# A change to a kernel

A Trainium2 kernel in raw Bass. Each change is traced through the code before it is run; then its result is given, and at the end why.

## The inputs

From the reference program:

~~~python
kernel_name = 'mk_cond_resid_d2_seqx_r2_a05498'
_drawn_inputs = setup_inputs
def setup_inputs(seed: int=0):
    np.random.seed(seed)
    _w = jnp.asarray
    def _rec_inputs():
        import jax
        import jax.numpy as jnp
        _rk = jax.random.key(seed)
        x = -0.000125 + 0.9999 * jax.random.normal(jax.random.fold_in(_rk, 1), (32, 128, 512), jnp.float32)
        _lenS = 128 - jax.random.randint(jax.random.fold_in(_rk, 7), (32,), 0, max(1, 128 // 4) + 1, jnp.int32)
        _lenS2 = 128 - jax.random.randint(jax.random.fold_in(_rk, 8), (32,), 0, max(1, 128 // 4) + 1, jnp.int32)
        cond_1024 = -0.00493535 + 1.00056 * jax.random.normal(jax.random.fold_in(_rk, 11), (32, 512), jnp.float32)
        return (x, cond_1024)
    x, cond_1024 = _rec_inputs()
    def _L0_cond_setup():
        import jax, jax.numpy as jnp
        import numpy as np
        N, T, D, H = (64, 256, 512, 512)
        key = jax.random.key(seed)
        k1, k2, k3, k4 = jax.random.split(key, 4)
        x = jax.random.normal(k1, (N, T, D), dtype=jnp.float32)
        h0 = jax.random.normal(k2, (N, H), dtype=jnp.float32)
        Wx = jax.random.normal(k3, (D, H), dtype=jnp.float32) / np.sqrt(D)
        Wh = jax.random.normal(k4, (H, H), dtype=jnp.float32) / np.sqrt(H)
        b = jnp.zeros((H,), dtype=jnp.float32)
        return {'x': x, 'h0': h0, 'Wx': Wx, 'Wh': Wh, 'b': b}
    _L0_cond_all = _L0_cond_setup()
    _L0_cond_in = {k: v for k, v in _L0_cond_all.items() if k in ('Wx', 'Wh', 'b')}
    del _L0_cond_all
    def _L1_cond_setup():
        import jax, jax.numpy as jnp
        import numpy as np
        import math
        N, T, D, H = (64, 256, 512, 512)
        key = jax.random.key(seed)
        k1, k2, k3, k4 = jax.random.split(key, 4)
        x = jax.random.normal(k1, (N, T, D), dtype=jnp.float32)
        h0 = jax.random.normal(k2, (N, H), dtype=jnp.float32)
        Wx = jax.random.normal(k3, (D, 4 * H), dtype=jnp.float32) / math.sqrt(D)
        Wh = jax.random.normal(k4, (H, 4 * H), dtype=jnp.float32) / math.sqrt(H)
        b = jnp.zeros((4 * H,), dtype=jnp.float32)
        return {'x': x, 'h0': h0, 'Wx': Wx, 'Wh': Wh, 'b': b}
    _L1_cond_all = _L1_cond_setup()
    _L1_cond_in = {k: v for k, v in _L1_cond_all.items() if k in ('Wx', 'Wh', 'b')}
    del _L1_cond_all
    return {'x': x, 'cond_1024': cond_1024, 'L0_cond_Wx': _L0_cond_in['Wx'], 'L0_cond_Wh': _L0_cond_in['Wh'], 'L0_cond_b': _L0_cond_in['b'], 'L1_cond_Wx': _L1_cond_in['Wx'], 'L1_cond_Wh': _L1_cond_in['Wh'], 'L1_cond_b': _L1_cond_in['b']}
def setup_inputs(seed=0):
    import zlib
    import numpy as np
    out = dict(_drawn_inputs(seed))
    spreads = {'L0_cond_b': (0.0, 0.1), 'L1_cond_b': (0.0, 0.295)}
    factors = {}
    for name, (base, spread) in spreads.items():
        noise = np.random.default_rng([zlib.crc32(name.encode()), seed]).standard_normal(out[name].shape)
        drawn = base * np.exp(spread * noise) if base else spread * noise
        out[name] = jnp.asarray(drawn.astype(out[name].dtype))
    for name, factor in factors.items():
        out[name] = (out[name] * factor).astype(out[name].dtype)
    return out
~~~

## The kernel

This version passes the check below. Parts that the changes do not touch are left out, as marked.

~~~python
from contextlib import ExitStack
import concourse.bass as bass
from concourse import mybir
ALU = mybir.AluOpType
ACT = mybir.ActivationFunctionType
F32 = mybir.dt.float32
F32R = mybir.dt.float32r
F16 = mybir.dt.float16
I32 = mybir.dt.int32
P = 128
TG = 4
DMA = 16
LAG = 6
# ... lines 14 to 19 stand in the diff
    J = H // P
    G = WhL.shape[1] // H
    GH = G * H
    GU = G * P
    NG = T // TG
    assert D == H and B * J == P and TG * B == P and J == TG and GU == 512 and B == 32
    ctx = ExitStack()
    with ctx:
        def sb(name, shape, dt=F32):
            return ctx.enter_context(nc.sbuf_tensor(name, shape, dt))
        def bank(name):
            return ctx.enter_context(nc.psum_tensor(name, [P, 512], F32))
        def sem(name):
            return ctx.enter_context(nc.semaphore(name))
        whl_raw = [sb(f"whl_raw{k}", [P, GH]) for k in range(J)]
        wxl_raw = [sb(f"wxl_raw{k}", [P, GH]) for k in range(J)]
        whl = [[sb(f"whl_hi{k}", [P, GH], F16) for k in range(J)], [sb(f"whl_lo{k}", [P, GH], F16) for k in range(J)]]
        wxl = [[sb(f"wxl_hi{k}", [P, GH], F16) for k in range(J)], [sb(f"wxl_lo{k}", [P, GH], F16) for k in range(J)]]
        wxr_hi = sb("wxr_hi", [P, J, H], F32R)
        wxr_lo = sb("wxr_lo", [P, J, H], F32R)
        whr = sb("whr", [P, J, H])
        wxr_raw = wxl_raw[J - 1]
        bias_l = sb("bias_l", [P, GU])
        bias_r = sb("bias_r", [P, P])
        xb = [sb(f"xb{i}", [P, TG, P]) for i in range(NX)]
        xT = sb("xT", [P, J, TG, B])
        xT_hi = [sb(f"xT_hi{i}", [P, J, P], F32R) for i in range(2)]
        xT_lo = [sb(f"xT_lo{i}", [P, J, P], F32R) for i in range(2)]
        yT = [sb(f"yT{i}", [P, J, TG, B]) for i in range(2)]
        yT_hi = [sb(f"yT_hi{i}", [P, J, TG, B], F16) for i in range(2)]
        yT_lo = [sb(f"yT_lo{i}", [P, J, TG, B], F16) for i in range(2)]
        xr = [sb(f"xr{i}", [P, TG, P]) for i in range(2)]
        h0n = sb("h0n", [P, P])
        h0T = sb("h0T", [P, P])
        pre_r = sb("pre_r", [P, P])
        h_r = [sb(f"h_r{i}", [P, P]) for i in range(2)]
        hT_r = sb("hT_r", [P, J, B])
# ... lines 57 to 61 left out
        tanh_c = sb("tanh_c", [P, P])
        h_l = [sb(f"h_l{i}", [P, P]) for i in range(2)]
        h_hi = sb("h_hi", [P, P], F16)
        h_lo = sb("h_lo", [P, P], F16)
# ... lines 66 to 72 stand in the diff
        ones = sb("ones", [P, P])
        w_peak = sb("w_peak", [P, 2])
        w_power = sb("w_power", [P, 2])
        w_inverse = sb("w_inverse", [P, 2])
        w_scale = sb("w_scale", [P, 2])
        w_unit = sb("w_unit", [P, 1])
        g_bound = sb("g_bound", [P, NG])
        g_power = sb("g_power", [P, NG])
# ... lines 81 to 92 stand in the diff
        s_bias_r = sem("bias_r_loaded")
        s_bias_l = sem("bias_l_loaded")
        s_whl = [sem(f"whl_loaded{k}") for k in range(J)]
# ... lines 96 to 108 left out
        peaks_all = sem("peaks_of_all_partitions")
        w_step = [sem("whl_scale_step"), sem("wxl_scale_step")]
        w_high = [sem("whl_high"), sem("wxl_high")]
        w_split = [sem("whl_split"), sem("wxl_split")]
        x_turned = sem("x_turned")
        x_high = sem("x_high")
        x_split = sem("x_split")
        x_peaked = sem("x_peaked")
        scale_step = sem("scale_step")
        xr_mm = sem("xr_product")
        xr_out = sem("xr_row_out")
        xr_done = sem("xr_row_done")
        rnn_mm = sem("rnn_product")
# ... lines 122 to 127 stand in the diff
        y_split = sem("y_split")
        xl_mm = sem("xl_product")
        lstm_mm = sem("lstm_product")
# ... lines 131 to 142 left out
        FIRST, END = -9, T + LAG
        WXR_AT = -6
        MAX_AT = {0: [0], 1: [1], 2: [2], 3: [3], 5: [4], 6: [5, 6], 7: [7]}
        SCALE_AT = {OF_H: 4, OF_X: 8}
        W_HIGH_AT = {4: [(OF_H, 0)], 5: [(OF_H, 1)], 6: [(OF_H, 2)], 7: [(OF_H, 3)],
                     9: [(OF_X, 0), (OF_X, 1)], 10: [(OF_X, 2)], 11: [(OF_X, 3)]}
        W_LOW_AT = {5: [(OF_H, 0)], 8: [(OF_H, 1), (OF_H, 2)], 9: [(OF_H, 3)],
# ... lines 150 to 161 stand in the diff
            if value > 0:
                eng.wait_ge(s, value)
        def group(step):
            return step // TG, step % TG
        def sliced_dram(t, first):
            v = t.rearrange("b t (j u) -> j b t u", j=J)
            return [v[j, :, first:first + TG, :] for j in range(J)]
        def chunk_rows(w, k):
            return w.rearrange("(p k) n -> k p n", k=J)[k]
        def by_chunk(v):
# ... lines 172 to 177 stand in the diff
        def load_x(eng, g):
            for j, src in enumerate(sliced_dram(x, g * TG)):
                eng.dma_start(xb[g % NX][quarter(j), :, :], src).then_inc(x_in[g % NX], DMA)
        @block.sync
        def _(sp):
            def load_chunk(dst, w, k, loaded):
                sp.dma_start(dst, chunk_rows(w, k)).then_inc(loaded, DMA)
            load_x(sp, 0)
            for k in range(J):
                load_chunk(wxr_raw[:, k * H:(k + 1) * H], WxR, k, s_wxr[k])
            sp.dma_start(h0n[:, :], h0.rearrange("b (j u) -> j b u", j=J)).then_inc(s_h0, DMA)
            for k in range(J):
                load_chunk(whr[:, k, :], WhR, k, s_whr)
            sp.dma_start(bias_r[:, :], bass.AP(tensor=bR.tensor, offset=0, ap=[[P, J], [0, B], [1, P]])).then_inc(s_bias_r, DMA)
            load_x(sp, 1)
            load_chunk(whl_raw[0][:, :], WhL, 0, s_whl[0])
            load_x(sp, 2)
            load_chunk(whl_raw[1][:, :], WhL, 1, s_whl[1])
            load_chunk(whl_raw[2][:, :], WhL, 2, s_whl[2])
            load_chunk(whl_raw[3][:, :], WhL, 3, s_whl[3])
            load_chunk(wxl_raw[0][:, :], WxL, 0, s_wxl[0])
            load_chunk(wxl_raw[1][:, :], WxL, 1, s_wxl[1])
            load_x(sp, 3)
            load_chunk(wxl_raw[2][:, :], WxL, 2, s_wxl[2])
            sp.wait_ge(wxr_split, J)
            load_chunk(wxl_raw[3][:, :], WxL, 3, s_wxl[3])
            for j in range(J):
                sp.dma_start(bias_l[quarter(j), :].rearrange("p (g u) -> p g u", g=G),
                             bass.AP(tensor=bL.tensor, offset=j * P, ap=[[0, B], [H, G], [1, P]])).then_inc(s_bias_l, DMA)
            for g in range(4, NX):
                load_x(sp, g)
            for g in range(NG):
# ... lines 210 to 215 stand in the diff
            sp.wait_ge(stored, DMA * J * NG)
        @block.gpsimd
        def _(pool):
# ... lines 219 to 223 left out
            def add_out(s):
                g, t = group(s)
                pool.wait_ge(lstm_h, s + 1)
                nc.gpsimd.tensor_tensor(xb[g % NX][:, t, :], xb[g % NX][:, t, :], h_l[s % 2][:, :], ALU.add).then_inc(out_done, 1)
            def add_y(r):
                g, t = group(r)
                if t == 0:
                    x_loaded(pool, g)
                    pool.wait_ge(x_turned, g + 1)
                    pool.wait_ge(x_peaked, g + 1)
                pool.wait_ge(rnn_h, r + 1)
                nc.gpsimd.tensor_tensor(xb[g % NX][:, t, :], xb[g % NX][:, t, :], h_r[r % 2][:, :], ALU.add).then_inc(y_done, 1)
            def add_bias(r):
                g, t = group(r)
                if r == 0:
# ... lines 239 to 251 stand in the diff
            def split_wxr(k):
                act.wait_ge(s_wxr[k], DMA)
                nc.scalar.activation(wxr_hi[:, k, :], wxr_raw[:, k * H:(k + 1) * H], ACT.Copy).then_inc(wxr_high, 1)
            def x_hi(g):
# ... lines 256 to 265 stand in the diff
                                     scale=g_scale[:, OF_X, g:g + 1]).then_inc(y_high, 1)
            def row_out(r):
                g, t = group(r)
                act.wait_ge(xr_mm, g + 1)
                wait(act, rnn_pre, r - 2 * TG + 1)
                for j in range(J):
                    done = nc.scalar.activation(xr[g % 2][quarter(j), t, :], ps_xr[g % 2][quarter(t), j * P:(j + 1) * P], ACT.Copy)
                done.then_inc(xr_out, 1)
            def weight_high(of, k):
# ... lines 275 to 280 stand in the diff
                act.wait_ge(lstm_pre, 2 * s + 2)
                nc.scalar.activation(gates[:, 3 * P:GU], pre_l[:, 3 * P:GU], ACT.Tanh).then_inc(lstm_act, 1)
                nc.scalar.activation(gates[:, 2 * P:3 * P], pre_l[:, 2 * P:3 * P], ACT.Sigmoid).then_inc(lstm_act, 1)
# ... lines 284 to 286 left out
            def rnn_tanh(r):
                act.wait_ge(rnn_pre, r + 1)
                wait(act, y_done, r - 1)
                nc.scalar.activation(h_r[r % 2][:, :], pre_r[:, :], ACT.Tanh).then_inc(rnn_h, 1)
            for k in range(FIRST, END):
                n, t = k // TG, k % TG
# ... lines 293 to 313 stand in the diff
            def start_state():
                dve.wait_ge(s_h0, DMA)
                nc.vector.transpose(hT_r[:, :, :], by_chunk(h0n[:, :])).then_inc(rnn_hT, 1)
                nc.vector.transpose(h0T[:, :].rearrange("p (k b) -> p k b", k=J), by_chunk(h0n[:, :])).then_inc(h0_turned, 1)
            def split_wxr(k):
                dve.wait_ge(wxr_high, k + 1)
                nc.vector.tensor_tensor(wxr_lo[:, k, :], wxr_raw[:, k * H:(k + 1) * H], wxr_hi[:, k, :].bitcast(F32),
# ... lines 321 to 335 stand in the diff
                                        mybir.AxisListType.X, ALU.max, apply_absolute_value=True).then_inc(x_peaked, 1)
            def turn_y(g):
                dve.wait_ge(y_done, TG * (g + 1))
                wait(dve, xl_mm, min(TG * (g - 1), S0))
                wait(dve, y_split, g - 1 - G0)
                nc.vector.transpose(yT[g % 2][:, :, :, :].rearrange("p k t b -> p t k b"),
                                    xb[g % NX][:, :, :].rearrange("p t (l k) -> p t k l", k=J)).then_inc(y_turned, 1)
            def y_lo(g):
                dve.wait_ge(y_high, g - G0 + 1)
                nc.vector.scalar_tensor_tensor(out=yT_lo[g % 2][:, :, :, :].rearrange("p k t b -> p (k t b)"),
                                               in0=yT[g % 2][:, :, :, :].rearrange("p k t b -> p (k t b)"),
                                               scalar=g_scale[:, OF_X, g:g + 1],
                                               in1=yT_hi[g % 2][:, :, :, :].rearrange("p k t b -> p (k t b)"),
                                               op0=ALU.mult, op1=ALU.subtract).then_inc(y_split, 1)
            def spread(exchange, n):
                dve.wait_ge(peaks_T, exchange + 1)
                nc.vector.tensor_reduce(peak_col[0:n, :], ps_pk[0:n, 0:P], mybir.AxisListType.X, ALU.max).then_inc(peaks_col, 1)
                dve.wait_ge(peaks_col, exchange + 1)
                if exchange == 0:
                    dve.wait_ge(ident_done, 1)
                nc.vector.tensor_scalar(peak_diag[0:n, 0:n], ident[0:n, 0:n], peak_col[0:n, :], None, ALU.mult).then_inc(peaks_diag, 1)
            def weight_scale(of):
                col, done = slice(of, of + 1), w_step[of]
                dve.wait_ge(peaks_all, EXCHANGE[of] + 1)
                nc.vector.tensor_reduce(w_peak[:, col], ps_pk[:, P:P + J], mybir.AxisListType.X, ALU.max).then_inc(done, 1)
                dve.wait_ge(done, 1)
                nc.vector.tensor_scalar(w_peak[:, col], w_peak[:, col], 2.0 ** -60, None, ALU.max).then_inc(done, 1)
                dve.wait_ge(done, 2)
                nc.vector.tensor_scalar(w_power[:, col].bitcast(I32), w_peak[:, col].bitcast(I32), 0x7F800000, None,
                                        ALU.bitwise_and).then_inc(done, 1)
                dve.wait_ge(done, 3)
                nc.vector.tensor_scalar(w_inverse[:, col], w_power[:, col], 2.0 ** -14, None, ALU.mult).then_inc(done, 1)
                dve.wait_ge(done, 4)
                nc.vector.reciprocal(w_scale[:, col], w_inverse[:, col]).then_inc(done, 1)
                dve.wait_ge(done, 5)
                if of == OF_X:
                    dve.wait_ge(w_step[OF_H], W_STEPS)
# ... lines 373 to 392 stand in the diff
                                               in1=split[of][0][k][:, :], op0=ALU.mult, op1=ALU.subtract).then_inc(w_split[of], 1)
            def weight_peak(i):
                of, k = i // J, i % J
                dve.wait_ge((s_whl, s_wxl)[of][k], DMA)
                nc.vector.tensor_reduce(peaks[:, i:i + 1], raw[of][k][:, :], mybir.AxisListType.X, ALU.max,
                                        apply_absolute_value=True).then_inc(w_peaked, 1)
            def cell(s):
                g, t = group(s)
                if s == 0:
                    dve.wait_ge(s_bias_l, DMA * J)
                dve.wait_ge(lstm_mm, s + 1)
                for half in (0, 1):
                    cols = slice(half * 2 * P, (half + 1) * 2 * P)
                    nc.vector.scalar_tensor_tensor(out=pre_l[:, cols], in0=ps_l[s % 2][:, cols],
                                                   scalar=1.0 if s < S0 else unscale[:, g:g + 1],
                                                   in1=bias_l[:, cols], op0=ALU.mult, op1=ALU.add).then_inc(lstm_pre, 1)
# ... lines 409 to 411 left out
                wait(dve, lstm_c, s)
                nc.vector.tensor_tensor(fc[:, :], gates[:, P:2 * P], c[:, :], ALU.mult).then_inc(lstm_fc, 1)
# ... lines 414 to 417 left out
            def hidden(s):
                n = s + 2 - S0
                dve.wait_ge(lstm_act, 4 * s + 4)
                if 0 < n and s + 1 < T:
                    g = (s + 1) // TG
                    factor = g_scale[:, OF_H, g:g + 1]
                    if n == 1:
                        dve.wait_ge(scale_step, X_STEPS)
                    wait(dve, lstm_hT_hi, n - 1)
                    nc.vector.scalar_tensor_tensor(out=h_hi[:, :], in0=gates[:, 2 * P:3 * P], scalar=factor, in1=tanh_c[:, :],
                                                   op0=ALU.mult, op1=ALU.mult).then_inc(lstm_hi, 1)
                    dve.wait_ge(lstm_hi, n)
                    nc.vector.transpose(hT_hi[:, :, :], by_chunk(h_hi[:, :])).then_inc(lstm_hT_hi, 1)
                wait(dve, out_done, s - 1)
                nc.vector.tensor_tensor(h_l[s % 2][:, :], gates[:, 2 * P:3 * P], tanh_c[:, :], ALU.mult).then_inc(lstm_h, 1)
# ... lines 433 to 435 left out
                elif s + 1 < T:
                    wait(dve, lstm_hT_lo, n - 1)
                    nc.vector.scalar_tensor_tensor(out=h_lo[:, :], in0=h_l[s % 2][:, :], scalar=factor, in1=h_hi[:, :],
                                                   op0=ALU.mult, op1=ALU.subtract).then_inc(lstm_lo, 1)
                    dve.wait_ge(lstm_lo, n)
                    nc.vector.transpose(hT_lo[:, :, :], by_chunk(h_lo[:, :])).then_inc(lstm_hT_lo, 1)
            def rnn_add(r):
                g, t = group(r)
# ... lines 444 to 472 stand in the diff
                for of, chunk in W_LOW_AT.get(k, []):
                    weight_low(of, chunk)
# ... lines 475 to 493 stand in the diff
                    start_state()
        @block.tensor
        def _(pe):
            def gate_slice(w, j):
                return w[:, :].rearrange("p (g j u) -> p j g u", j=J, u=P)[:, j, :, :]
            def recurrent_l(s):
                if s == 0:
                    pe.wait_ge(h0_turned, 1)
                elif s < S0:
                    pe.wait_ge(lstm_hT, s)
                if s < S0:
                    for k in range(J):
                        for j in range(J):
                            h_part = h0T[:, k * B:(k + 1) * B] if s == 0 else hT_l[:, k, :]
                            last = nc.tensor.matmul(ps_l[s % 2][quarter(j), :], h_part, gate_slice(whl_raw[k], j),
                                                    start=False, stop=(k == J - 1))
                    last.then_inc(lstm_mm, 1)
                    return
                if s == S0:
                    pe.wait_ge(w_split[OF_H], J)
                pe.wait_ge(lstm_hT_hi, s + 1 - S0)
                for h_part, w_part in ((0, 0), (0, 1), (1, 0)):
                    if h_part == 1:
                        pe.wait_ge(lstm_hT_lo, s + 1 - S0)
                    for k in range(J):
                        for j in range(J):
                            last = nc.tensor.matmul(ps_l[s % 2][quarter(j), :], (hT_hi, hT_lo)[h_part][:, k, :],
# ... lines 521 to 523 left out
            def recurrent_r(r):
# ... lines 525 to 527 left out
                for k in range(J):
                    for j in range(J):
                        last = nc.tensor.matmul(ps_r[quarter(j), 0:P], hT_r[:, k, :], whr[:, k, j * P:(j + 1) * P],
                                                start=(k == 0), stop=(k == J - 1))
                last.then_inc(rnn_mm, 1)
            def product_l(s):
                g, t = group(s)
                wait(pe, lstm_pre, 2 * (s - 1))
                if s < S0:
                    if t == 0:
                        pe.wait_ge(y_turned, g + 1)
                    for k in range(J):
# ... lines 540 to 542 left out
                        for j in range(J):
                            last = nc.tensor.matmul(ps_l[s % 2][quarter(j), :], yT[g % 2][:, k, t, :], gate_slice(wxl_raw[k], j),
# ... lines 545 to 549 left out
                if t == 0:
                    pe.wait_ge(y_split, g - G0 + 1)
                for y_part, w_part in ((0, 0), (0, 1), (1, 0)):
                    for k in range(J):
                        for j in range(J):
                            last = nc.tensor.matmul(ps_l[s % 2][quarter(j), :], (yT_hi, yT_lo)[y_part][g % 2][:, k, t, :],
                                                    gate_slice(wxl[w_part][k], j), start=(y_part == w_part == 0 and k == 0),
                                                    stop=False)
                last.then_inc(xl_mm, 1)
            def product_r(g, first, last):
                if first == 0:
                    pe.wait_ge(x_split, g + 1)
                    wait(pe, xr_out, TG * (g - 1))
                ps = ps_xr[g % 2][:, :]
                for k in range(first, last):
                    if g == 0:
                        pe.wait_ge(wxr_split, k + 1)
                    hi, lo = xT_hi[g % 2][:, k, :], xT_lo[g % 2][:, k, :]
                    nc.tensor.matmul(ps, hi, wxr_hi[:, k, :], start=(k == 0), stop=False)
                    nc.tensor.matmul(ps, hi, wxr_lo[:, k, :], start=False, stop=False)
# ... lines 570 to 575 stand in the diff
                nc.tensor.matmul(ps_pk[0:cols.stop - cols.start, 0:P], peaks[:, cols], ident[:, :], start=True,
                                 stop=True).then_inc(peaks_T, 1)
            def spread_peaks(exchange, n):
                if exchange == 0:
                    pe.wait_ge(ones_done, 1)
                pe.wait_ge(peaks_diag, exchange + 1)
                nc.tensor.matmul(ps_pk[:, P:P + n], ones[0:n, :], peak_diag[0:n, 0:n], start=True, stop=True).then_inc(peaks_all, 1)
            for k in range(FIRST, END):
# ... lines 584 to 615 stand in the diff
    import concourse.bacc as bacc
    from concourse.bass_utils import run_bass_kernel_spmd
    nc = bacc.Bacc("TRN2", target_bir_lowering=False, num_devices=1)
# ... lines 619 to 628 left out
~~~

## The check

Each version is built for the chip and then run in the instruction-level simulator with its race detector on. The run must end, and the outputs must be finite and agree with the reference within bounds. A version can fail by a data race, a semaphore race, a deadlock, NaN or inf, wrong values, a read of memory that it has not written, or a refusal by the build. The simulator fills memory that was never written with NaN and refuses most reads of bytes that still belong to an earlier tile.

## Change 1, to the kernel above

~~~diff
--- before.py
+++ after.py
@@ -14,6 +14,8 @@
 NX = 8
 S0 = 8
 G0 = S0 // TG
+R0 = 24
+RG = R0 // TG
 def rnn_lstm_kernel(nc, x, h0, WxR, WhR, bR, WxL, WhL, bL, out):
     B, T, D = x.shape
     H = WhR.shape[0]
@@ -66,7 +68,7 @@
         hT_l = sb("hT_l", [P, J, B])
         hT_hi = sb("hT_hi", [P, J, B], F16)
         hT_lo = sb("hT_lo", [P, J, B], F16)
-        peaks = sb("peaks", [P, 8 + NG])
+        peaks = sb("peaks", [P, 10 + NG])
         peak_col = sb("peak_col", [P, 1])
         peak_diag = sb("peak_diag", [P, 8])
         ident = sb("ident", [P, P])
@@ -81,12 +83,29 @@
         unscale = sb("unscale", [P, NG])
         g_inverse = sb("g_inverse", [P, 2, NG])
         g_scale = sb("g_scale", [P, 2, NG])
+        r_peak = sb("r_peak", [P, 2])
+        r_power = sb("r_power", [P, 2])
+        r_inverse = sb("r_inverse", [P, 2])
+        r_scale = sb("r_scale", [P, 2])
+        r_unit = sb("r_unit", [P, 1])
+        unscale_r = sb("unscale_r", [P, NG])
+        g_inverse_r = sb("g_inverse_r", [P, 2, NG])
+        g_scale_r = sb("g_scale_r", [P, 2, NG])
         OF_H, OF_X = 0, 1
         X_PEAK = 8
+        R_PEAK = 8 + NG
+        wxr_again = wxl_raw[0]
+        halves_r = [[whl_raw[of][:, :].bitcast(F16)[:, part * GH:(part + 1) * GH] for part in (0, 1)] for of in (0, 1)]
+        xT_late = wxl_raw[1][:, 0:J * TG * B].rearrange("p (k t b) -> p k t b", k=J, t=TG)
+        hT_r_hi, hT_r_lo = [wxl_raw[2][:, i * P:(i + 1) * P].bitcast(F16)[:, 0:J * B].rearrange("p (k b) -> p k b", k=J)
+                            for i in (0, 1)]
+        x16 = [[wxl_raw[3][:, (2 * part + i) * 2 * P:(2 * part + i + 1) * 2 * P].bitcast(F16).rearrange("p (k m) -> p k m", k=J)
+                for i in range(2)] for part in (0, 1)]
         ps_l = [bank("ps_l0"), bank("ps_l1")]
         ps_r = bank("ps_r")
         ps_xr = [bank("ps_xr0"), bank("ps_xr1")]
         ps_pk = bank("ps_pk")
+        ps_r16 = [bank("ps_r16_0"), bank("ps_r16_1")]
         s_h0 = sem("h0_loaded")
         s_wxr = [sem(f"wxr_loaded{k}") for k in range(J)]
         s_whr = sem("whr_loaded")
@@ -122,6 +141,20 @@
         rnn_pre = sem("rnn_preactivation")
         rnn_h = sem("rnn_h")
         rnn_hT = sem("rnn_h_turned")
+        s_wxr_again = sem("wxr_loaded_again")
+        r_peaked = sem("rnn_weights_peaked")
+        r_step = sem("rnn_weight_scale_step")
+        r_scale_step = sem("rnn_scale_step")
+        r_high = sem("rnn_weights_high")
+        r_split = sem("rnn_weights_split")
+        x16_high = sem("x16_high")
+        x16_split = sem("x16_split")
+        x16_mm = sem("x16_product")
+        r16_out = sem("rnn_other_half_out")
+        r16_sum = sem("rnn_other_half_with_bias")
+        rnn_hi = sem("rnn_hT_high")
+        rnn_lo = sem("rnn_hT_low")
+        yT_done = sem("yT_step")
         y_done = sem("y_step")
         y_turned = sem("y_turned")
         y_high = sem("y_high")
@@ -150,12 +183,23 @@
                     10: [(OF_X, 0), (OF_X, 1)], 11: [(OF_X, 2)], 12: [(OF_X, 3)]}
         HALVES_AT = {1: (1, 0), 2: (1, 1), 3: (2, 0), 4: (2, 1)}
         W_STEPS = 5
-        XG = 2
-        XM = (NG - G0) // XG
-        X_PEAKS_AT = 10
         X_STEPS = 6
+        R_STEPS = 5
+        RX_STEPS = 4
+        BATCHES = [(G0, 2)] + [(g, 4) for g in range(4, NG, 4)]
+        BATCH_AT = [10, 17] + [TG * g - 4 for g, _ in BATCHES[2:]]
+        R_SCALE_AT = 18
+        R_PEAK_AT = {13: OF_H, 16: OF_X}
+        R_HIGH_AT = {20: OF_H, 21: OF_X}
+        R_LOW_AT = {21: OF_H, 22: OF_X}
+        PEAK_AT = {-5: 0, 1: 1, 3: 2, 7: 3, 11: 4, 13: 5, 14: 6, 15: 7, 18: 8}
+        PEAK_AT.update({4 * g - 17: g for g in range(9, NG)})
         EXCHANGE = {OF_H: 0, OF_X: 1}
-        EXCHANGE_X = 2
+        EXCHANGE_R = 4
+        def exchange_x(i):
+            return i + 2 if i < 2 else i + 3
+        def batch_of(g):
+            return 0 if g < 4 else g // 4
         raw = [whl_raw, wxl_raw]
         split = [whl, wxl]
         def wait(eng, s, value):
@@ -172,6 +216,11 @@
             return v.rearrange("p (l k) -> p k l", k=J)
         def quarter(j):
             return slice(j * B, (j + 1) * B)
+        def xT_of(g):
+            return xT_late if g >= RG and g % 2 == 1 else xT
+        def weights_free(eng):
+            eng.wait_ge(xl_mm, S0)
+            eng.wait_ge(w_split[OF_X], J)
         def x_loaded(eng, g):
             eng.wait_ge(x_in[g % NX], DMA * J * (g // NX + 1))
         block = ctx.enter_context(nc.Block())
@@ -210,6 +259,9 @@
                 sp.wait_ge(out_done, TG * (g + 1))
                 for j, dst in enumerate(sliced_dram(out, g * TG)):
                     sp.dma_start(dst, xb[g % NX][quarter(j), :, :]).then_inc(stored, DMA)
+                if g == 1:
+                    weights_free(sp)
+                    sp.dma_start(wxr_again[:, :], WxR.rearrange("(p k) n -> p (k n)", k=J)).then_inc(s_wxr_again, DMA)
                 if g + NX < NG:
                     sp.wait_ge(stored, DMA * J * (g + 1))
                     load_x(sp, g + NX)
@@ -239,13 +291,25 @@
                     pool.wait_ge(s_bias_r, DMA)
                 pool.wait_ge(xr_out, r + 1)
                 nc.gpsimd.tensor_tensor(xr[g % 2][:, t, :], xr[g % 2][:, t, :], bias_r[:, :], ALU.add).then_inc(xr_done, 1)
+            def add_bias_r16(r):
+                pool.wait_ge(r16_out, r - R0 + 1)
+                nc.gpsimd.tensor_tensor(xr[r % 2][:, 0, :], xr[r % 2][:, 0, :], bias_r[:, :], ALU.add).then_inc(r16_sum, 1)
+            def add_yT(r):
+                g, t = group(r)
+                if t == 0:
+                    pool.wait_ge(x_turned, g + 1)
+                    wait(pool, y_split, g - 1 - G0)
+                pool.wait_ge(rnn_hT, r + 2)
+                nc.gpsimd.tensor_tensor(yT[g % 2][:, :, t, :], xT_of(g)[:, :, t, :], hT_r[:, :, :], ALU.add).then_inc(yT_done, 1)
             for k in range(FIRST, END):
-                n, t = k // TG, k % TG
                 if 0 <= k - LAG < T:
                     add_out(k - LAG)
+                if R0 <= k < T:
+                    add_bias_r16(k)
+                    add_yT(k)
                 if 0 <= k < T:
                     add_y(k)
-                if 0 <= k + 2 < T:
+                if 0 <= k + 2 < R0:
                     add_bias(k + 2)
         @block.scalar
         def _(act):
@@ -256,10 +320,21 @@
                 act.wait_ge(x_turned, g + 1)
                 wait(act, xr_mm, g - 1)
                 nc.scalar.activation(xT_hi[g % 2][:, :, :].rearrange("p k m -> p (k m)"),
-                                     xT[:, :, :, :].rearrange("p k t b -> p (k t b)"), ACT.Copy).then_inc(x_high, 1)
+                                     xT_of(g)[:, :, :, :].rearrange("p k t b -> p (k t b)"), ACT.Copy).then_inc(x_high, 1)
+            def x16_hi(g):
+                act.wait_ge(x_turned, g + 1)
+                act.wait_ge(r_scale_step, RX_STEPS * batch_of(g))
+                if g == RG:
+                    weights_free(act)
+                wait(act, x16_mm, TG * (g - 1) - R0)
+                nc.scalar.activation(x16[0][g % 2], xT_of(g)[:, :, :, :].rearrange("p k t b -> p k (t b)"), ACT.Copy,
+                                     scale=g_scale_r[:, OF_X, g:g + 1]).then_inc(x16_high, 1)
             def y_hi(g):
-                act.wait_ge(y_turned, g + 1)
-                act.wait_ge(scale_step, X_STEPS * ((g - G0) // XG + 1))
+                if g < RG:
+                    act.wait_ge(y_turned, g + 1)
+                else:
+                    act.wait_ge(yT_done, TG * (g + 1) - R0)
+                act.wait_ge(scale_step, X_STEPS * (batch_of(g) + 1))
                 wait(act, xl_mm, TG * (g - 1))
                 nc.scalar.activation(yT_hi[g % 2][:, :, :, :].rearrange("p k t b -> p (k t b)"),
                                      yT[g % 2][:, :, :, :].rearrange("p k t b -> p (k t b)"), ACT.Copy,
@@ -275,6 +350,27 @@
                 act.wait_ge(w_step[of], W_STEPS)
                 nc.scalar.activation(split[of][0][k][:, :], raw[of][k][:, :], ACT.Copy,
                                      scale=w_scale[:, of:of + 1]).then_inc(w_high[of], 1)
+            def rnn_weight_high(of):
+                act.wait_ge(r_step, R_STEPS)
+                act.wait_ge(lstm_mm, S0)
+                act.wait_ge(w_split[OF_H], J)
+                src = wxr_again[:, :] if of == OF_X else whr[:, :, :].rearrange("p k n -> p (k n)")
+                nc.scalar.activation(halves_r[of][0], src, ACT.Copy, scale=r_scale[:, of:of + 1]).then_inc(r_high, 1)
+            def other_half_out(r):
+                g, t = group(r)
+                act.wait_ge(rnn_mm, r + 1)
+                act.wait_ge(rnn_pre, r - 1)
+                nc.scalar.activation(xr[r % 2][0:64, 0, :], ps_r16[r % 2][64:128, 0:P], ACT.Copy, scale=unscale_r[64:128, g:g + 1])
+                nc.scalar.activation(xr[r % 2][64:128, 0, :], ps_r16[r % 2][0:64, P:2 * P], ACT.Copy,
+                                     scale=unscale_r[0:64, g:g + 1]).then_inc(r16_out, 1)
+            def rnn_h_hi(r):
+                g = (r + 1) // TG
+                act.wait_ge(rnn_hT, r + 2)
+                act.wait_ge(rnn_mm, r + 1)
+                if r == R0 - 1:
+                    weights_free(act)
+                act.wait_ge(r_scale_step, RX_STEPS * batch_of(g))
+                nc.scalar.activation(hT_r_hi[:, :, :], hT_r[:, :, :], ACT.Copy, scale=g_scale_r[:, OF_H, g:g + 1]).then_inc(rnn_hi, 1)
             def gate_values(s):
                 act.wait_ge(lstm_pre, 2 * s + 1)
                 nc.scalar.activation(gates[:, 0:2 * P], pre_l[:, 0:2 * P], ACT.Sigmoid).then_inc(lstm_act, 1)
@@ -293,21 +389,31 @@
                 if 0 <= k - LAG < T:
                     gate_values(k - LAG)
                     cell_tanh(k - LAG)
+                if R0 <= k < T:
+                    other_half_out(k)
+                if t == 2 and RG <= n + 1 < NG:
+                    x16_hi(n + 1)
+                if t == 0 and RG <= n - 1 < NG:
+                    y_hi(n - 1)
                 if 0 <= k < T:
                     rnn_tanh(k)
-                if 0 <= k + 2 < T:
+                if R0 - 1 <= k < T - 1:
+                    rnn_h_hi(k)
+                if 0 <= k + 2 < R0:
                     row_out(k + 2)
-                if t == 1 and 0 <= n + 2 < NG and n + 2 != 1:
+                if t == 1 and 0 <= n + 2 < RG and n + 2 != 1:
                     x_hi(n + 2)
                 if k == 0:
                     x_hi(1)
                 if k == WXR_AT:
                     for chunk in range(J):
                         split_wxr(chunk)
-                if t == 0 and G0 <= n - 1 < NG:
+                if t == 0 and G0 <= n - 1 < RG:
                     y_hi(n - 1)
                 for of, chunk in W_HIGH_AT.get(k, []):
                     weight_high(of, chunk)
+                if k in R_HIGH_AT:
+                    rnn_weight_high(R_HIGH_AT[k])
         @block.vector
         def _(dve):
             nc.vector.memset(c[:, :], 0.0).then_inc(c_zero, 1)
@@ -321,15 +427,24 @@
                                         ALU.subtract).then_inc(wxr_split, 1)
             def turn_x(g):
                 x_loaded(dve, g)
-                wait(dve, x_split, g)
-                nc.vector.transpose(xT[:, :, :, :].rearrange("p k t b -> p t k b"),
+                wait(dve, x_split, min(g, RG))
+                wait(dve, x16_split, g - 1 - RG)
+                wait(dve, yT_done, TG * (g - 1) - R0)
+                if g == RG + 1:
+                    weights_free(dve)
+                nc.vector.transpose(xT_of(g)[:, :, :, :].rearrange("p k t b -> p t k b"),
                                     xb[g % NX][:, :, :].rearrange("p t (l k) -> p t k l", k=J)).then_inc(x_turned, 1)
             def x_lo(g):
                 dve.wait_ge(x_high, g + 1)
                 nc.vector.tensor_tensor(xT_lo[g % 2][:, :, :].rearrange("p k m -> p (k m)"),
-                                        xT[:, :, :, :].rearrange("p k t b -> p (k t b)"),
+                                        xT_of(g)[:, :, :, :].rearrange("p k t b -> p (k t b)"),
                                         xT_hi[g % 2][:, :, :].rearrange("p k m -> p (k m)").bitcast(F32),
                                         ALU.subtract).then_inc(x_split, 1)
+            def x16_lo(g):
+                dve.wait_ge(x16_high, g - RG + 1)
+                nc.vector.scalar_tensor_tensor(out=x16[1][g % 2], in0=xT_of(g)[:, :, :, :].rearrange("p k t b -> p k (t b)"),
+                                               scalar=g_scale_r[:, OF_X, g:g + 1], in1=x16[0][g % 2],
+                                               op0=ALU.mult, op1=ALU.subtract).then_inc(x16_split, 1)
             def peak_of_x(g):
                 x_loaded(dve, g)
                 nc.vector.tensor_reduce(peaks[:, X_PEAK + g:X_PEAK + g + 1], xb[g % NX][:, :, :].rearrange("p t u -> p (t u)"),
@@ -373,20 +488,56 @@
                     nc.vector.tensor_scalar(w_unit[:, :], w_inverse[:, 0:1], w_inverse[:, 1:2], 2.0 ** -14, ALU.max,
                                             ALU.mult).then_inc(done, 1)
                     dve.wait_ge(done, W_STEPS + 1)
-            def x_scale(m):
-                cols, done = slice(G0 + m * XG, G0 + (m + 1) * XG), scale_step
-                dve.wait_ge(peaks_all, EXCHANGE_X + m + 1)
-                nc.vector.tensor_scalar(g_bound[:, cols], ps_pk[:, P:P + XG], 1.0, None, ALU.add).then_inc(done, 1)
-                dve.wait_ge(done, X_STEPS * m + 1)
+            def rnn_weight_scale():
+                dve.wait_ge(peaks_all, EXCHANGE_R + 1)
+                nc.vector.tensor_scalar(r_peak[:, :], ps_pk[:, P:P + 2], 2.0 ** -60, None, ALU.max).then_inc(r_step, 1)
+                dve.wait_ge(r_step, 1)
+                nc.vector.tensor_scalar(r_power[:, :].bitcast(I32), r_peak[:, :].bitcast(I32), 0x7F800000, None,
+                                        ALU.bitwise_and).then_inc(r_step, 1)
+                dve.wait_ge(r_step, 2)
+                nc.vector.tensor_scalar(r_inverse[:, :], r_power[:, :], 2.0 ** -14, None, ALU.mult).then_inc(r_step, 1)
+                dve.wait_ge(r_step, 3)
+                nc.vector.reciprocal(r_scale[:, :], r_inverse[:, :]).then_inc(r_step, 1)
+                nc.vector.tensor_scalar(r_unit[:, :], r_inverse[:, 0:1], r_inverse[:, 1:2], 2.0 ** -14, ALU.max,
+                                        ALU.mult).then_inc(r_step, 1)
+                dve.wait_ge(r_step, 5)
+            def x_scale(i):
+                (first, count), done = BATCHES[i], scale_step
+                cols = slice(first, first + count)
+                dve.wait_ge(peaks_all, exchange_x(i) + 1)
+                nc.vector.tensor_scalar(g_bound[:, cols], ps_pk[:, P:P + count], 1.0, None, ALU.add).then_inc(done, 1)
+                dve.wait_ge(done, X_STEPS * i + 1)
                 nc.vector.tensor_scalar(g_power[:, cols].bitcast(I32), g_bound[:, cols].bitcast(I32), 0x7F800000, None,
                                         ALU.bitwise_and).then_inc(done, 1)
-                dve.wait_ge(done, X_STEPS * m + 2)
+                dve.wait_ge(done, X_STEPS * i + 2)
                 nc.vector.tensor_scalar(unscale[:, cols], g_power[:, cols], w_unit[:, :], None, ALU.mult).then_inc(done, 1)
-                dve.wait_ge(done, X_STEPS * m + 3)
+                dve.wait_ge(done, X_STEPS * i + 3)
                 nc.vector.tensor_scalar(g_inverse[:, 0, cols], unscale[:, cols], w_scale[:, 0:1], None, ALU.mult).then_inc(done, 1)
                 nc.vector.tensor_scalar(g_inverse[:, 1, cols], unscale[:, cols], w_scale[:, 1:2], None, ALU.mult).then_inc(done, 1)
-                dve.wait_ge(done, X_STEPS * m + 5)
+                dve.wait_ge(done, X_STEPS * i + 5)
                 nc.vector.reciprocal(g_scale[:, :, cols], g_inverse[:, :, cols]).then_inc(done, 1)
+            def x_scale_r(i):
+                (first, count), done = BATCHES[i], r_scale_step
+                cols, before = slice(first, first + count), RX_STEPS * (i - 1)
+                dve.wait_ge(r_step, R_STEPS)
+                dve.wait_ge(scale_step, X_STEPS * i + 2)
+                nc.vector.tensor_scalar(unscale_r[:, cols], g_power[:, cols], r_unit[:, :], None, ALU.mult).then_inc(done, 1)
+                dve.wait_ge(done, before + 1)
+                nc.vector.tensor_scalar(g_inverse_r[:, 0, cols], unscale_r[:, cols], r_scale[:, 0:1], None, ALU.mult).then_inc(done, 1)
+                nc.vector.tensor_scalar(g_inverse_r[:, 1, cols], unscale_r[:, cols], r_scale[:, 1:2], None, ALU.mult).then_inc(done, 1)
+                dve.wait_ge(done, before + 3)
+                nc.vector.reciprocal(g_scale_r[:, :, cols], g_inverse_r[:, :, cols]).then_inc(done, 1)
+            def rnn_weight_peak(of):
+                if of == OF_X:
+                    dve.wait_ge(s_wxr_again, DMA)
+                src = wxr_again[:, :] if of == OF_X else whr[:, :, :].rearrange("p k n -> p (k n)")
+                nc.vector.tensor_reduce(peaks[:, R_PEAK + of:R_PEAK + of + 1], src, mybir.AxisListType.X, ALU.max,
+                                        apply_absolute_value=True).then_inc(r_peaked, 1)
+            def rnn_weight_low(of):
+                dve.wait_ge(r_high, of + 1)
+                src = wxr_again[:, :] if of == OF_X else whr[:, :, :].rearrange("p k n -> p (k n)")
+                nc.vector.scalar_tensor_tensor(out=halves_r[of][1], in0=src, scalar=r_scale[:, of:of + 1], in1=halves_r[of][0],
+                                               op0=ALU.mult, op1=ALU.subtract).then_inc(r_split, 1)
             def weight_low(of, k):
                 dve.wait_ge(w_high[of], k + 1)
                 nc.vector.scalar_tensor_tensor(out=split[of][1][k][:, :], in0=raw[of][k][:, :], scalar=w_scale[:, of:of + 1],
@@ -444,29 +595,57 @@
                 dve.wait_ge(xr_done, r + 1)
                 dve.wait_ge(rnn_mm, r + 1)
                 nc.vector.tensor_tensor(pre_r[:, :], ps_r[:, 0:P], xr[g % 2][:, t, :], ALU.add).then_inc(rnn_pre, 1)
+            def rnn_add_r16(r):
+                g, t = group(r)
+                dve.wait_ge(r16_sum, r - R0 + 1)
+                for m in (0, 1):
+                    half = slice(64 * m, 64 * (m + 1))
+                    last = nc.vector.scalar_tensor_tensor(out=pre_r[half, :], in0=ps_r16[r % 2][half, m * P:(m + 1) * P],
+                                                          scalar=unscale_r[half, g:g + 1], in1=xr[r % 2][half, 0, :],
+                                                          op0=ALU.mult, op1=ALU.add)
+                last.then_inc(rnn_pre, 1)
+            def rnn_h_lo(r):
+                g, n = (r + 1) // TG, r + 2 - R0
+                dve.wait_ge(rnn_hi, n)
+                nc.vector.scalar_tensor_tensor(out=hT_r_lo[:, :, :].rearrange("p k b -> p (k b)"),
+                                               in0=hT_r[:, :, :].rearrange("p k b -> p (k b)"),
+                                               scalar=g_scale_r[:, OF_H, g:g + 1],
+                                               in1=hT_r_hi[:, :, :].rearrange("p k b -> p (k b)"),
+                                               op0=ALU.mult, op1=ALU.subtract).then_inc(rnn_lo, 1)
             def rnn_turn(r):
                 dve.wait_ge(rnn_h, r + 1)
+                wait(dve, yT_done, r - R0)
                 nc.vector.transpose(hT_r[:, :, :], by_chunk(h_r[r % 2][:, :])).then_inc(rnn_hT, 1)
             for k in range(FIRST, END):
                 n, t = k // TG, k % TG
                 if 0 <= k - LAG < T:
                     cell(k - LAG)
-                if 0 <= k < T:
+                if 0 <= k < R0:
                     rnn_add(k)
+                if R0 <= k < T:
+                    rnn_h_lo(k - 1)
                 if 0 <= k - LAG < T:
                     hidden(k - LAG)
-                if 0 <= k < T - 1:
+                if 0 <= k < R0:
                     rnn_turn(k)
+                if R0 <= k < T:
+                    rnn_add_r16(k)
                 if t == 0 and G0 <= n - 1 < NG:
                     y_lo(n - 1)
-                if t == 1 and 0 <= n + 2 < NG and n + 2 != 1:
+                if t == 1 and 0 <= n + 2 < RG and n + 2 != 1:
                     turn_x(n + 2)
-                if t == 2 and 0 <= n + 2 < NG and n + 2 != 1:
+                if t == 1 and RG <= n + 1 < NG:
+                    turn_x(n + 1)
+                if t == 2 and 0 <= n + 2 < RG and n + 2 != 1:
                     x_lo(n + 2)
-                if t == 3 and 0 <= n < NG:
+                if t == 2 and RG <= n + 1 < NG:
+                    x16_lo(n + 1)
+                if t == 3 and 0 <= n < RG:
                     turn_y(n)
-                if t == 3 and 0 <= n + 2 < NG and n + 2 != 1:
-                    peak_of_x(n + 2)
+                if k in PEAK_AT:
+                    peak_of_x(PEAK_AT[k])
+                if R0 <= k < T:
+                    rnn_turn(k)
                 for of, at in SCALE_AT.items():
                     if k == at:
                         spread(EXCHANGE[of], J)
@@ -475,19 +654,27 @@
                 for of, at in SCALE_AT.items():
                     if k == at:
                         weight_scale(of)
-                m, after = divmod(k - X_PEAKS_AT, XG * TG)
-                if after == 0 and 0 <= m < XM:
-                    spread(EXCHANGE_X + m, XG)
-                if after == 1 and 0 <= m < XM:
-                    x_scale(m)
+                if k - 1 in BATCH_AT:
+                    x_scale(BATCH_AT.index(k - 1))
+                if k - 1 == R_SCALE_AT:
+                    rnn_weight_scale()
+                    x_scale_r(1)
+                if k - 1 in BATCH_AT[2:]:
+                    x_scale_r(BATCH_AT.index(k - 1))
+                if k in BATCH_AT:
+                    spread(exchange_x(BATCH_AT.index(k)), BATCHES[BATCH_AT.index(k)][1])
+                if k == R_SCALE_AT:
+                    spread(EXCHANGE_R, 2)
+                if k in R_PEAK_AT:
+                    rnn_weight_peak(R_PEAK_AT[k])
+                if k in R_LOW_AT:
+                    rnn_weight_low(R_LOW_AT[k])
                 if k == 0:
                     turn_x(1)
                 for i in MAX_AT.get(k, []):
                     weight_peak(i)
                 if k == 0:
                     x_lo(1)
-                if k == 1:
-                    peak_of_x(1)
                 if k == WXR_AT:
                     for chunk in range(J):
                         split_wxr(chunk)
@@ -570,6 +757,37 @@
                     done = nc.tensor.matmul(ps, lo, wxr_hi[:, k, :], start=False, stop=(k == J - 1))
                 if last == J:
                     done.then_inc(xr_mm, 1)
+            def quadrant_of_r16(w, chunk, c):
+                return w[:, chunk * H:(chunk + 1) * H].rearrange("p (m c u) -> p c m u", m=2, c=2)[:, c, :, :]
+            def recurrent_r16(r):
+                pe.wait_ge(rnn_hi, r + 1 - R0)
+                for h_part, w_part in ((0, 0), (0, 1), (1, 0)):
+                    if h_part == 1:
+                        pe.wait_ge(rnn_lo, r + 1 - R0)
+                    for k in (0, 1):
+                        for p in (0, 1):
+                            for c in (0, 1):
+                                last = nc.tensor.matmul(ps_r16[r % 2][quarter(2 * p + c), 0:2 * P],
+                                                        (hT_r_hi, hT_r_lo)[h_part][:, 2 * p + k, :],
+                                                        quadrant_of_r16(halves_r[OF_H][w_part], 2 * p + k, c), start=False,
+                                                        stop=(h_part == 1 and k == 1))
+                last.then_inc(rnn_mm, 1)
+            def product_r16(r):
+                g, t = group(r)
+                if r == R0:
+                    pe.wait_ge(r_split, 2)
+                if t == 0:
+                    pe.wait_ge(x16_split, g - RG + 1)
+                pe.wait_ge(rnn_pre, r - 1)
+                for x_part, w_part in ((0, 0), (0, 1), (1, 0)):
+                    for k in (0, 1):
+                        for p in (0, 1):
+                            for c in (0, 1):
+                                last = nc.tensor.matmul(ps_r16[r % 2][quarter(2 * p + c), 0:2 * P],
+                                                        x16[x_part][g % 2][:, 2 * p + k, t * B:(t + 1) * B],
+                                                        quadrant_of_r16(halves_r[OF_X][w_part], 2 * p + k, c),
+                                                        start=(x_part == w_part == 0 and k == 0), stop=False)
+                last.then_inc(x16_mm, 1)
             def turn_peaks(exchange, cols):
                 if exchange == 0:
                     pe.wait_ge(ident_done, 1)
@@ -584,32 +802,46 @@
                 n, t = k // TG, k % TG
                 if 0 <= k - LAG < T:
                     recurrent_l(k - LAG)
-                if 0 <= k < T:
+                if 0 <= k < R0:
                     recurrent_r(k)
-                m, after = divmod(k - X_PEAKS_AT, XG * TG)
                 for of, at in SCALE_AT.items():
                     if k == at:
                         pe.wait_ge(w_peaked, J * (of + 1))
                         if of == OF_X:
                             pe.wait_ge(w_step[OF_H], 1)
                         turn_peaks(EXCHANGE[of], slice(J * of, J * (of + 1)))
-                if after == 0 and 0 <= m < XM:
-                    pe.wait_ge(x_peaked, G0 + XG * (m + 1))
+                if k - 1 in BATCH_AT:
+                    i = BATCH_AT.index(k - 1)
+                    spread_peaks(exchange_x(i), BATCHES[i][1])
+                if k - 1 == R_SCALE_AT:
+                    spread_peaks(EXCHANGE_R, 2)
+                if k in BATCH_AT:
+                    i = BATCH_AT.index(k)
+                    first, count = BATCHES[i]
+                    pe.wait_ge(x_peaked, first + count)
                     pe.wait_ge(w_step[OF_X], 1)
-                    wait(pe, scale_step, X_STEPS * m)
-                    turn_peaks(EXCHANGE_X + m, slice(X_PEAK + G0 + m * XG, X_PEAK + G0 + (m + 1) * XG))
-                if after == 1 and 0 <= m < XM:
-                    spread_peaks(EXCHANGE_X + m, XG)
+                    wait(pe, scale_step, X_STEPS * i)
+                    if i == 2:
+                        pe.wait_ge(r_step, 1)
+                    turn_peaks(exchange_x(i), slice(X_PEAK + first, X_PEAK + first + count))
+                if k == R_SCALE_AT:
+                    pe.wait_ge(r_peaked, 2)
+                    pe.wait_ge(scale_step, X_STEPS + 1)
+                    turn_peaks(EXCHANGE_R, slice(R_PEAK, R_PEAK + 2))
                 if 0 <= k - LAG + 1 < T:
                     product_l(k - LAG + 1)
                 for of, at in SCALE_AT.items():
                     if k == at:
                         spread_peaks(EXCHANGE[of], J)
-                if t == 0 and 0 <= n + 1 < NG and n + 1 not in (1, 2):
+                if t == 0 and 0 <= n + 1 < RG and n + 1 not in (1, 2):
                     product_r(n + 1, 0, J)
                 if k in HALVES_AT:
                     g, half = HALVES_AT[k]
                     product_r(g, half * J // 2, (half + 1) * J // 2)
+                if R0 <= k < T:
+                    recurrent_r16(k)
+                if R0 <= k + 1 < T:
+                    product_r16(k + 1)
 _INS = ["x", "cond_1024", "L0_cond_Wx", "L0_cond_Wh", "L0_cond_b", "L1_cond_Wx", "L1_cond_Wh", "L1_cond_b"]
 def kernel(**inputs):
     import numpy as np
~~~

### Trace

1. Hunks in order, with x of shape (32,128,512), so T=128, NG=32, TG=4.
 - Constants: R0=24, RG=6.
 - Buffers: `peaks` grows by 2 columns; small `r_*` tiles are added; views over `whl_raw[0..1]` (`halves_r`) and `wxl_raw[0..3]` (`wxr_again`, `xT_late`, `hT_r_hi/lo`, `x16`); two banks `ps_r16`.
 - Semaphores: 14 new ones.
 - Schedule: `BATCHES`, `BATCH_AT`, `PEAK_AT` and the exchange numbers replace XG/XM.
 - Helpers `xT_of`, `weights_free`.
 - Sync: reload of WxR into `wxr_again` after group 1 is stored.
 - Pool: `add_bias_r16`, `add_yT`; `add_bias` stops at r=23.
 - ACT: `x16_hi`, `rnn_weight_high`, `other_half_out`, `rnn_h_hi`; `y_hi` is called from two places.
 - DVE: `x16_lo`, `rnn_weight_scale`, `x_scale`, `x_scale_r`, weight peaks and lows, `rnn_add_r16`, `rnn_h_lo`; `rnn_turn` and peaks are moved.
 - PE: `recurrent_r16`, `product_r16`, new peak exchanges.

2. PSUM count: 2 `ps_l` + 1 `ps_r` + 2 `ps_xr` + 1 `ps_pk` + 2 `ps_r16` = 8 banks, exactly the eight that the Trainium skill's PSUM page gives. SBUF growth is about 1 KiB.

3. Views: `whl_raw[of]` is [P,2048] fp32, which is 4096 fp16; two parts of GH=2048 each hold J*H=2048. `xT_late` takes 512 fp32 of `wxl_raw[1]`. `x16` takes four runs of 256 fp32 of `wxl_raw[3]`, 512 fp16 each. All fit.

4. Does anything write these views while the old weights are still in use? `rnn_weight_high` waits `lstm_mm` >= S0 and `w_split[OF_H]` >= 4, covering the raw recurrent weights. The reload, `x16_hi(6)`, `turn_x(7)` and `rnn_h_hi(23)` each call `weights_free`, requiring `xl_mm` >= 8 and `w_split[OF_X]` >= 4. Closed by those waits, given increments of `xl_mm` on steps below S0, whose lines are left out.

5. Layout of `ps_r16`: output quarter 2p+c, columns m*128, holds chunk pair p's share of block j=2m+c. For m=0 the halves are `[0:64, 0:P]` and `[64:128, 0:P]`; for m=1 they are `[64:128, P:2P]` and `[0:64, P:2P]`. `other_half_out` copies exactly the other one, with the scale taken from the input's partitions. The start flag comes once per quadrant at k=0. Layout holds.

6. Peak exchanges: BATCHES are (2,2),(4,4),(8,4)...(28,4); BATCH_AT is 10,17,28,44,...,108. At 17, `x_peaked` >= 8 is needed; group 7's peak is at k=15. At 28, 12 is needed; group 11 is at 4*11-17=27. At k=18, PE waits `scale_step` >= 7, the read made by `x_scale(1)` of exchange 3, before exchange 4 overwrites `ps_pk`. Exchange 5 waits `r_step` >= 1. Numbers 2,3,4,5 come in order. Closed.

7. Reload: SP waits out_done >= 8, met at k=13, and `rnn_weight_peak(OF_X)` stands at k=16. Closed.

8. xT reuse: `turn_x(8)` at k=29 waits x16_split >= 1 and yT_done >= 4, both for group 6, which owns the same `xT`. `turn_x(6)` waits x_split >= 6. Closed.

9. `hT_r` reuse: `rnn_turn(r)` waits yT_done >= r-24, so `add_yT(r-1)` has read the previous state; `rnn_hi` and `rnn_lo` feed the product whose result precedes the tanh. Ordered.

10. Queue order in the first half-precision step, k=24 (n=6, t=0). ACT issues, in program order: gate and cell work for s=18, `other_half_out(24)`, no `x16_hi` (t is not 2), then `if t == 0 and RG <= n - 1 < NG`. Here n-1=5 and 6 <= 5 is false, so no `y_hi` there. Next come `rnn_tanh(24)` and `rnn_h_hi(24)` (23 <= 24 < 127). Only later comes `if t == 0 and G0 <= n - 1 < RG: y_hi(n - 1)`, with 2 <= 5 < 6, which issues `y_hi(5)`.

11. What does `rnn_h_hi(24)` need? `act.wait_ge(rnn_hT, r + 2)`, that is 26. `start_state` gives 1 and each `rnn_turn(r)` one more, so `rnn_turn(0..23)` reach 25, and only `rnn_turn(24)` reaches 26.

12. Where is `rnn_turn(24)` on DVE? The early call is guarded by `0 <= k < R0` and does not fire at 24. The late one, `if R0 <= k < T: rnn_turn(k)`, stands after the peaks. Before it, in the same k, stand `rnn_add_r16(24)` and `if t == 0 and G0 <= n - 1 < NG: y_lo(n - 1)`, which is `y_lo(5)`.

13. `y_lo(5)` begins `dve.wait_ge(y_high, g - G0 + 1)`, that is 4. `y_hi(2)`, `y_hi(3)` and `y_hi(4)` at k=12,16,20 make 3. The fourth is `y_hi(5)`, issued only at k=24, behind `rnn_h_hi(24)`. So ACT stands at `rnn_hT` >= 26, DVE at `y_high` >= 4, and each increment lies behind the other's wait. The Trainium skill's PSUM page gives ScalarE and VectorE queues as strict FIFO, so neither instruction can overtake.

14. Does another path raise either semaphore? `rnn_hT` is raised only by `start_state` and `rnn_turn`; `y_high` only by `y_hi`, with one call per group. None does. For later groups `y_hi(6)` at k=28 takes the early branch before `rnn_tanh`, so only the boundary group 5 is caught. At k=23, `rnn_h_hi(23)` needs 25, given by the early `rnn_turn(23)`, and t=3 brings no `y_lo`. The loop therefore reaches k=24.

15. Remaining places, briefly: `rnn_add_r16` takes one PSUM tensor input, legal; its collision with ACT on the bank is ordered by r16_out and r16_sum; `pre_r` is protected by `rnn_turn(r-1)`'s wait on `rnn_h`.

16. Weighing: no race, layout or space fault came out of the other steps. The ACT/DVE cycle at k=24 depends on no timing and occurs on every schedule, before any row from 24 on is finished. The forecast is a hang.

Verdict before the run: it deadlocks (chance of passing: 3 in 100).

### Result

The version deadlocked.

~~~text
DeadlockException: Deadlock detected!
simulate(): machine quiescent with 45 timeline(s) still parked — deadlock:
  core 0 I-10459: parked on SemWait { wait: SyncWait { sync_type: semaphore, id: 171, ant_name: Some("y_split"), wait_mode: sem_ge_imm, wait_value: Some(4), wait_reg: None }, receive_overhead_ns: 29 }
  core 0 I-10476:
~~~

## Trying a fix

Steps 10 to 13 found it. The printed wait, `y_split` >= 4, fits PE's `product_l(20)` at k=25, which lacks `y_lo(5)`; the text is cut at I-10476. ACT must issue `y_hi(5)` before `rnn_h_hi(24)`, where later groups already have theirs.

~~~diff
--- before.py
+++ after.py
@@ -394,5 +394,5 @@
                 if t == 2 and RG <= n + 1 < NG:
                     x16_hi(n + 1)
-                if t == 0 and RG <= n - 1 < NG:
+                if t == 0 and RG - 1 <= n - 1 < NG:
                     y_hi(n - 1)
                 if 0 <= k < T:
@@ -409,5 +409,5 @@
                     for chunk in range(J):
                         split_wxr(chunk)
-                if t == 0 and G0 <= n - 1 < RG:
+                if t == 0 and G0 <= n - 1 < RG - 1:
                     y_hi(n - 1)
                 for of, chunk in W_HIGH_AT.get(k, []):
~~~

At k=24 `y_hi(5)` now needs only `turn_y(5)` from k=23, `scale_step` >= 12 and `xl_mm` >= 16, all supplied earlier. Then `y_lo(5)`, `rnn_turn(24)` and `rnn_h_hi(24)` follow in that order. Each group still gets one call, and group 5 keeps its `y_turned` wait. The recounted waits of later groups close, so the main risk is a race or wrong value in steps from 24 on that the hang hid. Chance of passing: 82 in 100.

The patched version passed the check.

The run confirms that groups 5 to 31 close; the patched version was not run on a chip. The patch cures the fault and keeps the whole change. On the scalar queue `rnn_tanh(24)` now stands behind `y_hi(5)`. "ACT must issue `y_hi(5)` before `rnn_h_hi(24)`" is too strong: on the vector queue, `rnn_turn(24)` placed ahead of `y_lo(5)` would break the cycle too. The two hunks belong together: with the first alone `y_hi(5)` would be issued twice, with the second alone never.

## Why change 1 failed

The deciding rule is the one that step 13 takes from the Trainium skill's PSUM page: ScalarE and VectorE queues are strict FIFO, so neither increment can overtake the wait in front of it. A chip would hang too (not run). Before the change `rnn_turn(k)` stood ahead of `y_lo` in every step that called both, and no printed wait on the scalar queue was on `rnn_hT`.

The trace in hindsight. The forecast was right, and steps 10 to 13 decided it; recounted, they hold. The trace did not name the printed wait, `y_split` >= 4, but that follows from `y_lo(5)` never issuing. Step 4 rested on left-out lines for the `xl_mm` increments below S0 and said so. Step 14's claim that only group 5 is caught fits the patched version, which moves only that call. The other closings (banks, views, exchanges, reload) are borne out by the patched version in the simulator, which settles nothing about a chip.

To carry over. When a change moves calls on in-order queues, list each queue's program order for every kind of iteration, the one at a boundary included, and check that no wait on one queue stands ahead of the increment that a wait on another needs, while the increment that it needs itself stands behind that other wait. Such a cycle can also run over more than two queues.
